# A change to a kernel

A Trainium2 kernel in raw Bass. Each change is traced through the code before it is run; then its result is given, and at the end why.

## The inputs

From the reference program:

~~~python
kernel_name = 'mk_metaformer_d2_conv_nhwc768_r4_6e9143'
~~~

The reference program's inputs, by name, type and shape:

~~~text
x: float32 [8, 16, 16, 192]
L0_conv_w_qkv: float32 [576, 192]
L0_conv_b_qkv: float32 [576]
L0_conv_w_proj: float32 [192, 192]
L0_conv_b_proj: float32 [192]
L0_ffn_Wg: float32 [32, 192]
L0_ffn_e_bias: float32 [32]
L0_ffn_W_gate_up: float32 [32, 192, 928]
L0_ffn_W_down: float32 [32, 464, 192]
L0_ffn_Wsg: float32 [192, 928]
L0_ffn_Wsu: float32 [192, 928]
L0_ffn_Wsd: float32 [928, 192]
L1_conv_Wq: float32 [192, 192]
L1_conv_bq: float32 [192]
L1_conv_Wk: float32 [192, 192]
L1_conv_bk: float32 [192]
L1_conv_Wv: float32 [192, 192]
L1_conv_bv: float32 [192]
L1_conv_Wo: float32 [192, 192]
L1_conv_bo: float32 [192]
L1_ffn_norm1_w: float32 [192]
L1_ffn_w_qkv: float32 [192, 288]
L1_ffn_w_out: float32 [192, 192]
L1_ffn_norm2_w: float32 [192]
L1_ffn_w_router: float32 [192, 16]
L1_ffn_w_gate_up: float32 [16, 192, 768]
L1_ffn_w_down: float32 [16, 384, 192]
~~~

## The kernel

This version passes the check below. Parts that the changes do not touch are left out, as marked.

~~~python
from contextlib import ExitStack
import numpy as np
import concourse.bass as bass
from concourse import mybir
P = 128
B, IMG, C = 8, 16, 192
NT = B * IMG * IMG // P
TOK = NT * P
NH, HD = 12, 16
WIN = 7
KC, KP, KH = 2, C // 2, C - P
E0, I0, IS0, TOP0, CAP = 32, 464, 928, 6, 48
SLOT = 64
NPAIR = E0 // 2
DC0 = 4
DP0 = I0 // DC0
SC = IS0 // DP0
# ... lines 18 to 35 left out
CF = {}
CB = {}
def _lay(table, items):
    at = 0
# ... lines 40 to 47 left out
def constants():
# ... lines 49 to 51 left out
    def put(arr, table, name, val):
        at, n = table[name]
# ... lines 54 to 96 left out
        self.last_of_tile = {}
        for t, width, k0, kw, pieces, mask in kinds:
# ... lines 99 to 102 left out
        self.batches = []
# ... lines 104 to 107 left out
        self.batch_of = {u: b for b, us in enumerate(self.batches) for u in us}
        self.by_dve = (self.n + 1) // 2
        self.by_act = self.n // 2
NEIGH = Attention([(0, 2, 0, KW0, [(0, P, 0), (P, KW0 - P, 1)], ("mask_n", 0)),
                   (1, 2, 2 * P - KW0, KW0, [(0, KW0 - P, 2), (KW0 - P, P, 1)], ("mask_n", 2 * KW0))])
WINDOW = Attention([(0, 4, 0, P, [(0, P, 0)], ("mask_w", 0)),
                    (1, 4, P, P, [(0, P, 1)], ("mask_w", 0))])
CAUSAL = Attention([(0, 4, 0, P, [(0, P, 0)], ("mask_c0", 0)),
# ... lines 116 to 118 left out
def build(nc, d, out):
    ctx = ExitStack()
    with ctx:
# ... lines 122 to 127 left out
        def cst(name):
            at, n = CF[name]
            return cf[:, at:at + n]
        def cstb(name, off=0, n=None):
            at, m = CB[name]
            return cb[:, at + off:at + off + (n if n is not None else m - off)]
# ... lines 134 to 139 left out
        wqkv = sb("wqkv", [KP, KC, 3 * C])
        wproj = sb("wproj", [KP, KC, C])
# ... lines 142 to 150 left out
        R = sb("R", [P, E1 * (GU1 + DN1)])
# ... lines 152 to 154 left out
        def carve(words, at_end):
            if at_end:
                high[0] -= words
                start = high[0]
            else:
                start = low[0]
                low[0] += words
            assert low[0] <= high[0], (low, high)
            return R[:, start:start + words]
# ... lines 164 to 167 left out
        wsd = carve(SC * C, False).rearrange("p (c f) -> p c f", c=SC)
# ... lines 169 to 174 left out
        xn = carve(2 * C, True).rearrange("p (t c) -> p t c", t=2)
        xnT_all = carve(KC * 2 * P, True).rearrange("p (k t) -> p k t", k=KC)
        xnT = xnT_all[0:KP, :, :]
        qk_parts = carve(4 * NH * P // 2, True).bitcast(BF16).rearrange("p (r s e) -> p r s e", s=8, e=HD)
        qkT = carve(2 * NH * P, True).bitcast(BF16).rearrange("p (h t) -> p h t", h=2 * NH)
        v_sb = carve(3 * NH * HV, True).rearrange("p (v h e) -> p v h e", v=3, h=NH)
        probs = carve(3 * 512, True).rearrange("p (b k) -> p b k", b=3)
        probsT = carve(4 * 512, True).rearrange("p (b k) -> p b k", b=4)
# ... lines 183 to 188 stand in the diff
                  .rearrange("p (e s) -> p e s", e=E0) for t in range(2)]
        hT_words = carve(SC * 2 * P, True)
        hT = hT_words[0:DP0, :].rearrange("p (c t) -> p c t", c=SC)
        comb_s = hT_words.bitcast(BF16).rearrange("p (t j k) -> p t j k", t=2, j=NPAIR)
        neg_max = sb("neg_max", [P, 4, 4])
        rden = sb("rden", [P, 2, NH])
# ... lines 195 to 199 left out
        sig = sb("sig", [P, 2, E0])
# ... lines 201 to 203 left out
        mask = sb("mask", [P, 2, E0])
        mask_b = sb("mask_b", [P, 2, E0], BF16)
        before0 = sb("before0", [P, E0], BF16)
        tokinfo = sb("tokinfo", [P, 2, 3], BF16)
        wsum = sb("wsum", [P, 2, 2])
        pos = sb("pos", [P, 2, E0])
# ... lines 210 to 213 left out
        scratch = sb("scratch", [P, 16])
# ... lines 215 to 240 left out
        place_i = sb("place_i", [P, 2], I32)
        places = sb("places", [P, NSORT])
        place_f = sb("place_f", [P, 2])
        tile_n = sb("tile_n", [P, NSORT])
# ... lines 245 to 251 stand in the diff
        sorted_x = nc.dram_tensor("sorted_x", [NSORT * P, ROW1], F32)
        token_y = nc.dram_tensor("token_y", [2 * TOK + 2 * P, C], F32)
        rows0_t = rows0[:, :].rearrange("(i t p) c -> i p t c", t=2, p=P)
        S = {}
        def s(name):
            if name not in S:
                S[name] = sem(name)
            return S[name]
        def per_image(a, name):
            return {"scores": a.n, "max": a.n, "exp": a.n, "pt": a.n, "pv": 2 * NB, "pta": a.by_act, "ptd": a.by_dve,
                    "read": 2, "norm": 2, "ot": 2, "den": 2, "qkT": 4 if a is CAUSAL else 6, "qkTa": 3,
                    "qkTd": 1 if a is CAUSAL else 3, "qkv": 2 if a is CAUSAL else 3,
                    "v": 0 if a is CAUSAL else 1}.get(name, 1)
        def psem(name):
            return s(f"att_{name}")
        def count(a, name, i, k):
# ... lines 268 to 270 left out
            before = B * per_image(NEIGH, name) + (per_image(WINDOW, name) if a is CAUSAL else 0)
            return i * turn + (before + k)
        def await_(eng, a, name, i, k):
            eng.wait_ge(psem(name), count(a, name, i, k))
# ... lines 275 to 312 left out
        def k_ap(a, h, k0, kw):
            return qkT[:, NH + (h // REP if a is CAUSAL else h), k0:k0 + kw]
        def v_ap(a, h, vt):
            return v_causal[:, vt, h // REP, :] if a is CAUSAL else v_sb[:, vt, h, :]
        def piece_cols(pieces, width):
# ... lines 318 to 326 stand in the diff
                q, k = q[1:], k[1:]
            return order
        def run(steps):
            for step in steps:
                step()
        def split_qk(a, i, link):
            nq, nk = 2 * NH, 2 * qk_rows(a, 0)[2]
# ... lines 334 to 339 left out
            def first():
                await_(nc.vector, a, "read", i, 2)
                if a is WINDOW and not isinstance(i, int):
                    await_(nc.vector, CAUSAL, "qkT", i - 1, per_image(CAUSAL, "qkT"))
                link(nc.vector.tensor_copy(one(2, 0), f))
            def last():
                link.inc(nc.vector.tensor_tensor(one(0, 5), f[:, 0:nq], one(0, 1), ALU.subtract))
                link(nc.vector.tensor_tensor(one(1, 4), f[:, nq:nq + nk], one(1, 1), ALU.subtract))
# ... lines 348 to 351 left out
            def places_k():
                nc.vector.tensor_copy(part(1, 3, 2, 2), part(1, 0).to_broadcast([P, nk, 2, HD]))
                nc.vector.tensor_copy(part(1, 2, 2, 5), part(1, 1).to_broadcast([P, nk, 2, HD]))
                nc.vector.tensor_copy(one(1, 6), one(1, 4)).then_inc(psem("parts"), 1)
            return [first,
# ... lines 357 to 365 stand in the diff
                        row = k0 + h0 - NH + h if is_k else q0 + h0 + h
                        ins = nc.tensor.transpose(bank[:, :].bitcast(BF16)[:, (h * 2 + t) * P:(h * 2 + t + 1) * P],
# ... lines 368 to 386 stand in the diff
                    ins = nc.tensor.matmul(bank[:, g * kw:(g + 1) * kw], q_ap(h, t), k_ap(a, h, k0, kw),
                                           start=False, stop=(g == len(heads) - 1))
                ins.then_inc(psem("scores"), 1)
# ... lines 390 to 395 stand in the diff
                    else:
                        await_(pe, a, "pta", i, u // 2)
                for (c0, _, _), at in piece_cols(pieces, len(heads)):
                    for g in range(len(heads)):
                        ins = nc.tensor.transpose(PT[u % 2][:, at + g * P:at + (g + 1) * P],
                                                  probs[:, u % 3, g * kw + c0:g * kw + c0 + P], ident)
                ins.then_inc(psem("pt"), 1)
            def pv(b):
                us = a.batches[b]
                t, width, pieces = a.groups[us[0]][0], len(a.groups[us[0]][1]), a.groups[us[0]][4]
                if b == 0:
                    await_(pe, a, "qkTa", i, per_image(a, "qkTa"))
                    await_(pe, a, "qkTd", i, per_image(a, "qkTd"))
                if b == 0 and a is not CAUSAL:
                    await_(pe, a, "v", i, 1)
                for u in us:
                    await_(pe, a, "pta" if u % 2 else "ptd", i, u // 2 + 1)
                for k, ((_, _, vt), at) in enumerate(piece_cols(pieces, width)):
                    for u in us:
                        for g, h in enumerate(a.groups[u][1]):
                            j, col = h % 4, (h // 4) * P
                            ins = nc.tensor.matmul(OB[t][j * HV:(j + 1) * HV, col:col + P], v_ap(a, h, vt),
                                                   probsT[:, u % 4, at + g * P:at + (g + 1) * P],
                                                   start=(k == 0), stop=(k == len(pieces) - 1))
                ins.then_inc(psem("pv"), 1)
            def denominators(t):
                await_(pe, a, "ot", i, t + 1)
                for b in range(NB):
                    ins = nc.tensor.transpose(OB[t][:, b * P:(b + 1) * P], oT[:, t, b * P:(b + 1) * P], ident)
                ins.then_inc(psem("den"), 1)
# ... lines 426 to 451 stand in the diff
            _, heads, _, _, pieces, _ = a.groups[u]
            w = len(heads) * P
            if all(n == P for _, n, _ in pieces):
                return copy(probsT[:, u % 4, 0:len(pieces) * w], PT[u % 2][:, 0:len(pieces) * w])
            for (_, n, _), at in piece_cols(pieces, len(heads)):
                ins = copy(probsT[0:n, u % 4, at:at + w], PT[u % 2][0:n, at:at + w])
            return ins
        def attention_dve(dve, a, i, link, between={}):
            def copy_pt(u):
                await_(dve, a, "pt", i, u + 1)
                if u >= 4:
                    await_(dve, a, "pv", i, a.batch_of[u - 4] + 1)
                copies_pt(nc.vector.tensor_copy, a, u).then_inc(psem("ptd"), 1)
            def normalise(t):
                await_(dve, a, "den", i, t + 1)
                ov = OB[t][:, 0:NH * HV].rearrange("p (h e) -> p h e", e=HV)
                link(nc.vector.reciprocal(rden[:, t, :], ov[:, :, HD]))
                nc.vector.tensor_tensor(o_sb[:, t, :].rearrange("p (h e) -> p h e", e=HD), ov[:, :, 0:HD],
                                        rden[:, t, :].unsqueeze(2).to_broadcast([P, NH, HD]), ALU.mult)\
                    .then_inc(psem("norm"), 1)
            for u in range(a.n + 2):
                if u < a.n:
                    _, heads, _, kw, _, _ = a.groups[u]
# ... lines 475 to 493 stand in the diff
            for u in range(a.n + 2):
                if u in before:
                    before[u]()
                if u < a.n:
                    _, heads, _, kw, _, _ = a.groups[u]
                    await_(act, a, "max", i, u + 1)
                    if u >= 3:
# ... lines 501 to 507 stand in the diff
                    v = u - 2
                    await_(act, a, "pt", i, v + 1)
# ... lines 510 to 517 stand in the diff
                .then_inc(psem("oTc"), 1)
        def qk_copies_act(act, a, i):
            def step(n, h0, heads, bank):
                await_(act, a, "qkT", i, n + 1)
                nc.scalar.activation(qkT[:, h0:h0 + heads, :].rearrange("p h t -> p (h t)"),
                                     bank[:, :].bitcast(BF16)[:, 0:heads * 256], ACT.Copy,
                                     scale=float(HD) ** -0.5).then_inc(psem("qkTa"), 1)
            return [lambda n=n, g=g: step(n, *g[1:]) for n, g in enumerate(head_groups(a)) if not g[0]]
        def qk_copies_dve(dve, a, i):
            def step(n, h0, heads, bank):
                await_(dve, a, "qkT", i, n + 1)
                nc.vector.tensor_copy(qkT[:, h0:h0 + heads, :].rearrange("p h t -> p (h t)"),
                                      bank[:, :].bitcast(BF16)[:, 0:heads * 256]).then_inc(psem("qkTd"), 1)
            return [lambda n=n, g=g: step(n, *g[1:]) for n, g in enumerate(head_groups(a)) if g[0]]
        def transpose_rows(rows, first, second):
            nc.tensor.transpose(M0[:, first:first + P], rows[:, 0:P], ident)
            for k in range(2):
                ins = nc.tensor.matmul(M0[half(k), second:second + P], rows[:, P:C], ident, start=True, stop=True)
# ... lines 536 to 565 stand in the diff
            for t, bank in qk_banks(a):
                await_(dve, a, "qkv", i, t + 1)
                nc.vector.tensor_tensor(qk.rearrange("p (s t h) e -> p s t (h e)", s=2, t=2)[:, :, t, :],
                                        bank[:, 0:2 * C].rearrange("p (s n) -> p s n", s=2),
                                        brow[:, 0:2 * C].rearrange("p (s n) -> p s n", s=2), ALU.add)\
                    .then_inc(psem("read"), 1)
            await_(dve, a, "qkv", i, 3)
# ... lines 573 to 579 left out
        def turns(eng, n, body, first=0):
# ... lines 581 to 585 left out
        def image_x(i):
            return x_all[:, bass.ds(2 * i, 2), :]
        def two(psum_cols):
            return psum_cols.rearrange("p (t c) -> p t c", t=2)
# ... lines 590 to 614 left out
        BACK = 4
# ... lines 616 to 618 left out
        def _(sp):
# ... lines 620 to 622 left out
            sp.dma_start(wqkv[:, :, :], chunked(d["L0_conv_w_qkv"])).then_inc(s("wqkv_loaded"), 16)
            sp.dma_start(brow[:, :], d["brow0"]).then_inc(s("wqkv_loaded"), 16)
            sp.dma_start(y0_words[:, 0:NCB], d["cb"]).then_inc(s("cb_loaded"), 16)
            sp.dma_start(wproj[:, :, :], chunked(d["L0_conv_w_proj"])).then_inc(s("wproj_loaded"), 16)
# ... lines 627 to 630 left out
            sp.dma_start(wsd[:, :, :], d["shared_dn"].rearrange("p (c n) -> p c n", c=SC)).then_inc(s("wsd_loaded"), 16)
# ... lines 632 to 637 left out
            for dst, src in ((wqkvf, chunked(d["L1_ffn_w_qkv"])), (wof, chunked(d["L1_ffn_w_out"])),
                             (norm_w, d["norm_w"]), (wr1, chunked(d["L1_ffn_w_router"]))):
                sp.dma_start(dst[:, :, :], src).then_inc(s("wf_loaded"), 16)
# ... lines 641 to 648 left out
            sp.wait_ge(s("a_done"), B + 1)
            for dst, src in ((wqkv, chunked(d["L1_conv_w"])), (wproj, chunked(d["L1_conv_Wo"])), (brow, d["brow1"])):
                sp.dma_start(dst[:, :] if len(dst.shape) == 2 else dst[:, :, :], src).then_inc(s("wc_loaded"), 16)
# ... lines 652 to 660 left out
            sp.wait_ge(s("b_y"), NPAIR // 2)
# ... lines 662 to 674 left out
            for b in range(BACK):
                n0, n1 = b * NT // BACK, (b + 1) * NT // BACK
                for k in range(2):
                    sp.dma_start(y_back[:, k, n0:n1, :], ty[k][:, n0:n1, :]).then_inc(s(f"back{b}"), 16)
# ... lines 679 to 684 left out
        def _(pool):
            def root(link, src, eps):
                link(nc.gpsimd.tensor_tensor(rstd[:, :], src, cst("neg")[:, eps:eps + 2], ALU.add))
                return nc.gpsimd.tensor_tensor(rstd[:, :], rstd[:, :], cst("neg")[:, 0:2], ALU.pow)
# ... lines 689 to 711 left out
            pool.wait_ge(s("b_rows_rest"), 16 * (NPAIR - 2))
# ... lines 713 to 715 left out
            def c_root(link, name, k, src, eps):
                pool.wait_ge(s(name), k)
                root(link, src, eps).then_inc(s("c_rstd"), 1)
# ... lines 719 to 756 left out
            with pool.Fori(0, NSORT // 2) as n:
                pool.wait_ge(s("f_yc"), n + 2)
                nc.gpsimd.tensor_tensor(scratch[:, 9:10], cst("back"), cst("back"), ALU.add).then_inc(s("f_go"), 1)
                for r in range(2):
                    pool.indirect_dma_start(out=token_y[:, :],
                                            out_offset=bass.IndirectOffsetOnAxis(place_i[:, r:r + 1], 0),
                                            in_=y_f[:, r, :], in_offset=None).then_inc(s("f_stored"), 16)
                pool.wait_ge(s("f_go"), n + 1)
        @block.scalar
# ... lines 766 to 778 stand in the diff
                act.wait_ge(s("a_logits"), i + 1)
                nc.scalar.activation(expl[:, :, :], two(M1[:, 0:2 * E0]), ACT.Exp, scale=-1.0).then_inc(s("a_expl"), 1)
                for g in range(GP):
                    act.wait_ge(s("a_gu"), GP * i + g + 1)
                    if g >= 3:
# ... lines 784 to 789 stand in the diff
            def b_rows(jj):
                act.wait_ge(s("b_xT"), jj + 1)
                nc.scalar.activation(xsT[:, :, :, :], M0[:, :].rearrange("p (r k t) -> p r k t", r=2, k=KC),
                                     ACT.Copy).then_inc(s("b_xTc"), 1)
            act.wait_ge(s("b_rows_first"), 16 * 2)
            nc.scalar.activation(xs[:, :, :], slot_rows[:, 0:2, 0:C], ACT.Copy).then_inc(s("b_x"), 1)
            b_rows(0)
            def b_body(jj, more):
                for r in range(2):
                    act.wait_ge(s(f"b_gu{r}"), 2 * jj + 1)
                    nc.scalar.activation(h_sb[:, r, :], (S0, O0)[r][:, 0:I0], ACT.Silu).then_inc(s(f"b_silu{r}"), 1)
# ... lines 801 to 803 left out
                nc.scalar.activation(hTs[0:DP0, 0, :], PT[0][0:DP0, :], ACT.Copy).then_inc(s("b_hTc0"), 1)
            turns(act, NPAIR // 2, b_body)
            def c_copy(k):
                act.wait_ge(s("c_xT"), k)
                copy_pair(xnT).then_inc(s("c_xTc"), 1)
# ... lines 809 to 839 left out
            def f_rows(n):
                act.wait_ge(s("f_xT"), n + 2)
                nc.scalar.activation(xsT[0:KP, :, :, :], M0[0:KP, :].rearrange("p (r k t) -> p r k t", r=2, k=KC),
                                     ACT.Copy).then_inc(s("f_xTc"), 1)
            f_rows(0)
            def f_body(n, more):
# ... lines 846 to 850 left out
                nc.scalar.activation(hTs[:, 0, 0:FF], PT[0][:, 0:FF], ACT.Copy).then_inc(s("f_hTc0"), 1)
# ... lines 852 to 855 left out
        def _(dve):
# ... lines 857 to 868 left out
            for n, (name, by) in enumerate(ahead):
                nc.vector.memset(scratch[:, n + 1:n + 2], 0.0).then_inc(s(name), by)
            def a_norm(link, i, k):
                return (lambda: ln_stats(link, i, s("a_var")),
                        lambda: (dve.wait_ge(s("a_rstd"), k), ln_apply(xn, i).then_inc(s("a_xn"), 1)))
# ... lines 874 to 883 left out
            nc.vector.tensor_copy(empty[:, :, C], cst("place")[:, NT:NT + 2]).then_inc(s("set"), 1)
            dve.wait_ge(s("wqkv_loaded"), 32)
            conv_qkv_dve(dve, NEIGH, brow, 0)
            run(split_qk(NEIGH, 0, link))
            link.end()
            dve.wait_ge(s("set"), 1)
            nc.vector.memset(onehot[0][:, :, :], 0.0)
            nc.vector.memset(onehot[1][:, :, :], 0.0)
            run(qk_copies_dve(dve, NEIGH, 0))
            dve.wait_ge(s("x1_loaded"), 16)
            def a_tail(link, i):
                dve.wait_ge(s("a_shared"), i + 1)
# ... lines 896 to 914 stand in the diff
                ln_apply(row0, i).then_inc(s("a_tn"), 1)
                if more:
                    conv_qkv_dve(dve, NEIGH, brow, i + 1)
                    run(split_qk(NEIGH, i + 1, link))
                dve.wait_ge(s("a_expl"), i + 1)
                if first:
# ... lines 921 to 935 left out
                nc.vector.tensor_copy(mask_b[:, :, :], mask[:, :, :]).then_inc(s("a_mask"), 1)
                link(nc.vector.tensor_tensor(expl[:, :, :], sig[:, :, :], mask[:, :, :], ALU.mult))
                link(nc.vector.tensor_reduce(wsum[:, :, 0], expl[:, :, :], AX, ALU.add))
                link(nc.vector.tensor_scalar(wsum[:, :, 0], wsum[:, :, 0], 1e-20, None, ALU.add))
                link(nc.vector.reciprocal(wsum[:, :, 1], wsum[:, :, 0]))
                for t in range(2):
# ... lines 942 to 961 stand in the diff
                    a_tail(link, i)
                elif not first:
                    link.end()
            a_body(0, True, True)
            turns(dve, B, a_body, first=1)
            nc.vector.scalar_tensor_tensor(ids_f[:, :], ids_acc[:, :, 0], float(P), ids_acc[:, :, 1], ALU.mult, ALU.add)\
# ... lines 968 to 979 left out
            def b_body(jj, more):
# ... lines 981 to 987 left out
                nc.vector.tensor_copy(hTs[0:DP0, 1, :], PT[1][0:DP0, :]).then_inc(s("b_hTc1"), 1)
# ... lines 989 to 993 left out
                nc.vector.memset(scratch[:, 14:15], 0.0).then_inc(s("b_yc"), 1)
# ... lines 995 to 1002 left out
            dve.wait_ge(s("b_rows_rest"), 16 * (NPAIR - 2))
# ... lines 1004 to 1014 left out
            def c_norm(i, k):
                dve.wait_ge(s("c_rstd"), k)
                ln_apply(xn, i).then_inc(s("c_xn"), 1)
# ... lines 1018 to 1025 left out
            def c_body(i, more):
                link = Links(dve, s("c_link"), i, LINKS["C"])
                link.base = link.base + C_FIRST
                await_(dve, WINDOW, "proj", i, 1)
# ... lines 1030 to 1033 left out
                nc.vector.memset(scratch[:, 13:14], 0.0).then_inc(s("c_u"), 1)
# ... lines 1035 to 1041 left out
                rms(0, xn, 4 * i + 3).then_inc(s("c_xn"), 1)
                nq = 15 * HD
                for t, bank in ((0, S0), (1, S1)):
                    await_(dve, CAUSAL, "qkv", i, t + 1)
                    raw = bank[:, 0:nq].rearrange("p (h e) -> p h e", e=HD)
                    q0, k0, nk = qk_rows(CAUSAL, t)
                    for wait, dst, tab in ((link.inc, rope_c, "cos"), (link, rope_s, "sin")):
                        wait(nc.vector.tensor_tensor(dst, raw, cst(tab)[:, t * HD:(t + 1) * HD].unsqueeze(1)
# ... lines 1050 to 1057 left out
                    nc.vector.tensor_copy(v_causal[:, t, :, 0:HD],
                                          bank[:, nq:nq + NKV * HD].rearrange("p (h e) -> p h e", e=HD))\
                        .then_inc(psem("read"), 1)
# ... lines 1061 to 1070 left out
                await_(dve, CAUSAL, "proj", i, 1)
                link(nc.vector.tensor_tensor(u_sb[:, :, :], u_sb[:, :, :], two(M1[:, 0:2 * C]), ALU.add))
                nc.vector.memset(scratch[:, 13:14], 0.0).then_inc(s("c_u"), 1)
# ... lines 1074 to 1167 left out
            def f_body(n, more, first=False):
# ... lines 1169 to 1173 left out
                nc.vector.scalar_tensor_tensor(places[:, bass.ds(2 * n, 2)], place_f[:, :], float(TOK), xf[:, :, C],
                                               ALU.mult, ALU.add).then_inc(s("f_place"), 1)
# ... lines 1176 to 1181 left out
                nc.vector.tensor_copy(hTs[:, 1, 0:FF], PT[1][:, 0:FF]).then_inc(s("f_hTc1"), 1)
# ... lines 1183 to 1188 left out
                nc.vector.tensor_copy(y_f[:, :, :], two(M1[:, 0:2 * C])).then_inc(s("f_yc"), 1)
            f_body(0, True, True)
            turns(dve, NSORT // 2, f_body, first=1)
            for b in range(BACK):
                dve.wait_ge(s(f"back{b}"), 32)
                n0, n1 = b * NT // BACK, (b + 1) * NT // BACK
                for k in range(2):
# ... lines 1196 to 1199 left out
                    if k == 0:
                        dve.wait_ge(s("g_link"), n1)
        @block.tensor
        def _(pe):
            pe.wait_ge(s("cf_loaded"), 16)
# ... lines 1205 to 1217 stand in the diff
            pe.wait_ge(s("shared_loaded"), 16)
# ... lines 1219 to 1229 stand in the diff
                        rows = rows_of(k, 0)
# ... lines 1231 to 1243 stand in the diff
                                rows, at = rows_of(k, part), (2 * g + c) * DP0
                                ins = nc.tensor.matmul(GATE[g % 3][part][0:DP0, c * 256:(c + 1) * 256],
# ... lines 1246 to 1282 stand in the diff
                pe.wait_ge(s("b_x"), jj + 1)
                for r in range(2):
                    ins = transpose_rows(xs[:, r, :], r * 256, r * 256 + P)
                ins.then_inc(s("b_xT"), 1)
            def b_gate_up(jj):
                for r in range(2):
# ... lines 1289 to 1291 left out
                    banks = ((S0, S1), (O0, O1))[r]
# ... lines 1293 to 1329 left out
            pe.wait_ge(s("b_done"), LINKS["B"] * (NPAIR // 2))
            pe.wait_ge(s("wc_loaded"), 16 * 3)
            pe.wait_ge(s("wf_loaded"), 16 * 4)
            def c_comb(i, t):
                pe.wait_ge(s("c_onehot"), 2 * i + t + 1)
                for j in range(NPAIR):
                    for k0, k1 in (((0, 2), (2, 3)) if j == 0 else ((2, 3), (0, 2))):
                        ins = nc.tensor.matmul(COMB[t][:, 0:(k1 - k0) * C], comb_s[:, t, j, :],
                                               y0_all[:, j, k0:k1, :].rearrange("p s c -> p (s c)"),
                                               start=(j == 0 and k0 == 0), stop=(j == NPAIR - 1 and k0 == 0))
                ins.then_inc(s("c_comb"), 1)
            def c_norm(src, k):
                pe.wait_ge(*src)
                transpose_pair(pe, xn).then_inc(s("c_xT"), 1)
                pe.wait_ge(s("c_xTc"), k)
# ... lines 1345 to 1351 stand in the diff
            def c_body(i, more):
                if more:
                    c_comb(i + 1, 0)
                c_norm((s("c_xn"), 2 * i + 2), 3 * i + 2)
                for t, bank in ((0, S0), (1, S1)):
                    for k in range(KC):
                        ins = nc.tensor.matmul(bank[:, 0:18 * HD], xnT[:, k, t * P:(t + 1) * P], wqkvf[:, k, :],
                                               start=(k == 0), stop=(k == KC - 1))
                    ins.then_inc(psem("qkv"), 1)
                if more:
                    c_comb(i + 1, 1)
                transpose_qk(pe, CAUSAL, i)
# ... lines 1364 to 1370 stand in the diff
                project(pe, CAUSAL, wof, i)
                if more:
                    transpose_qk(pe, WINDOW, i + 1)
                pe.wait_ge(s("c_mr"), i + 1)
# ... lines 1375 to 1389 left out
            tri, ones = cstb("tri"), cstb("ones")
# ... lines 1391 to 1393 left out
            nc.tensor.matmul(T1[:, 0:E1], ones, before_all[:, NT, :], start=True, stop=True).then_inc(s("e_pos"), 1)
# ... lines 1395 to 1495 left out
~~~

## The check

Each version is built for the chip and then run in the instruction-level simulator with its race detector on. The run must end, and the outputs must be finite and agree with the reference within bounds. A version can fail by a data race, a semaphore race, a deadlock, NaN or inf, wrong values, a read of memory that it has not written, or a refusal by the build. The simulator fills memory that was never written with NaN and refuses most reads of bytes that still belong to an earlier tile.

## Change 1, to the kernel above

~~~diff
--- before.py
+++ after.py
@@ -183,6 +183,7 @@
         o_sb = carve(2 * C, True).rearrange("p (t c) -> p t c", t=2)
         oT = carve(2 * NB * P, True).rearrange("p (t c) -> p t c", t=2)
         row0 = carve(2 * (C + E0), True).rearrange("p (t c) -> p t c", t=2)
+        headT = carve(KC * 2 * P, True).rearrange("p (k t) -> p k t", k=KC)[0:KP, :, :]
         y0_words = carve(NPAIR * 3 * C // 2, True)
         y0_all = y0_words.bitcast(BF16).rearrange("p (j s c) -> p j s c", j=NPAIR, s=3)
         onehot = [y0_words[:, t * E0 * SLOT // 2:(t + 1) * E0 * SLOT // 2].bitcast(BF16)
@@ -245,7 +246,12 @@
         y_back = R[:, 0:2 * NT * C].rearrange("p (k n c) -> p k n c", k=2, n=NT)
         BK = [ctx.enter_context(nc.psum_tensor(f"bank{j}", [P, 512], F32)) for j in range(8)]
         S0, S1, T0, T1, O0, O1, M0, M1 = BK
-        SCORE, PT, OB, COMB = [S0, S1, M0, M1], [T0, T1], [O0, O1], [T0, M1]
+        PT, OB, COMB = [T0, T1], [O0, O1], [T0, M1]
+        def score_banks(a):
+            return [S0, S1, M0] if a is NEIGH else [S0, S1, M0, M1]
+        def score_bank(a, u):
+            return score_banks(a)[u % len(score_banks(a))]
+        POS, IDS = 2 * C, 2 * C + 2 * E0
         GATE = [(T0, T1), (O0, O1), (S0, S1)]
         GP = SC // 2
         rows0 = nc.dram_tensor("rows0", [TOK, C + E0], F32)
@@ -318,9 +324,10 @@
             order = sorted(range(len(pieces)), key=lambda c: -pieces[c][1])
             return [(pieces[c], k * width * P) for k, c in enumerate(order)]
         def head_groups(a):
-            q = [(False, h, 4, (S0, S1, O0)[n]) for n, h in enumerate(range(0, NH, 4))]
+            qb, kb = ((S0, O0, T0), (S1, O1, T1)) if a is NEIGH else ((S0, S1, O0), (T0, T1, O1))
+            q = [(False, h, 4, qb[n]) for n, h in enumerate(range(0, NH, 4))]
             k = [(True, NH, NKV, T1)] if a is CAUSAL else \
-                [(True, NH + h, 4, (T0, T1, O1)[n]) for n, h in enumerate(range(0, NH, 4))]
+                [(True, NH + h, 4, kb[n]) for n, h in enumerate(range(0, NH, 4))]
             order = []
             while q or k:
                 order += q[:1] + k[:1]
@@ -357,9 +364,10 @@
                     lambda: link(nc.vector.tensor_tensor(f, f, one(2, 0), ALU.subtract)),
                     lambda: link(nc.vector.tensor_copy(one(2, 1), f)),
                     last, places_q, places_k]
-        def transpose_qk(pe, a, i):
+        def transpose_qk(pe, a, i, bank_free=lambda n: None):
             await_(pe, a, "parts", i, 1)
-            for is_k, h0, heads, bank in head_groups(a):
+            for n, (is_k, h0, heads, bank) in enumerate(head_groups(a)):
+                bank_free(n)
                 for h in range(heads):
                     for t in range(2):
                         q0, k0, _ = qk_rows(a, t)
@@ -368,19 +376,22 @@
                                                   qk_parts[:, row, :, :].rearrange("p s e -> p (s e)"), cstb("identb"))
                 ins.then_inc(psem("qkT"), 1)
         def attention_pe(pe, a, i, routed=None, extra={}):
+            late = 4 if a is NEIGH else 3
+            def fill(key):
+                if key in extra:
+                    extra[key]()
             def scores(u):
                 t, heads, k0, kw, _, (mname, moff) = a.groups[u]
-                if u >= 4:
-                    await_(pe, a, "exp", i, u - 3)
-                if u == 2 and a is NEIGH:
-                    pe.wait_ge(s("a_done"), i + 1)
+                banks = len(score_banks(a))
+                if u >= banks:
+                    await_(pe, a, "exp", i, u - banks + 1)
                 if u == 3 and routed is not None:
                     pe.wait_ge(s("c_expl"), routed)
                 if u < 2 or heads[0] % 4 == 0:
                     n = max(heads[0] // 4, u % 2 if u < 2 else 0) + 1
                     await_(pe, a, "qkTa", i, n)
                     await_(pe, a, "qkTd", i, min(n, per_image(a, "qkTd")))
-                bank = SCORE[u % 4]
+                bank = score_bank(a, u)
                 nc.tensor.matmul(bank[:, 0:len(heads) * kw], cstb("identb"), cstb(mname, moff, len(heads) * kw),
                                  start=True, stop=False)
                 for g, h in enumerate(heads):
@@ -390,6 +401,9 @@
             def transposes(u):
                 t, heads, k0, kw, pieces, _ = a.groups[u]
                 await_(pe, a, "exp", i, u + 1)
+                if u == 0 and a is NEIGH:
+                    await_(pe, a, "qkTa", i, per_image(a, "qkTa"))
+                    await_(pe, a, "qkTd", i, per_image(a, "qkTd"))
                 if u >= 2:
                     if u % 2 == 0:
                         await_(pe, a, "ptd", i, u // 2)
@@ -426,26 +440,32 @@
             for u in range(a.n + 3):
                 if u < a.n:
                     scores(u)
-                if u in extra:
-                    extra[u]()
+                fill(u)
                 if 2 <= u < a.n + 2:
                     transposes(u - 2)
-                if u >= 3 and u - 3 == a.batches[a.batch_of[u - 3]][-1]:
-                    pv(a.batch_of[u - 3])
-                if u == a.last_of_tile[0] + 5:
+                fill((u, "transposed"))
+                for b, us in enumerate(a.batches):
+                    if u == min(us[-1] + late, a.n + 2):
+                        pv(b)
+                if u == a.last_of_tile[0] + late + 2:
                     denominators(0)
+            fill("weighted")
             denominators(1)
+            fill("turned")
             for t in range(2):
                 await_(pe, a, "norm", i, t + 1)
                 for k in range(KC):
                     ins = nc.tensor.transpose(M0[0:KP, k * 256 + t * P:k * 256 + (t + 1) * P],
                                               o_sb[:, t, :].rearrange("p (f k) -> p k f", k=KC)[:, k, :], ident)
             ins.then_inc(psem("oT"), 1)
+            fill("normalised")
+        def projected(a):
+            return T0 if a is NEIGH else M1
         def project(pe, a, w, i):
             await_(pe, a, "oTc", i, 1)
             for t in range(2):
                 for k in range(KC):
-                    ins = nc.tensor.matmul(M1[:, t * C:(t + 1) * C], xnT[:, k, t * P:(t + 1) * P], w[:, k, :],
+                    ins = nc.tensor.matmul(projected(a)[:, t * C:(t + 1) * C], xnT[:, k, t * P:(t + 1) * P], w[:, k, :],
                                            start=(k == 0), stop=(k == KC - 1))
             ins.then_inc(psem("proj"), 1)
         def copies_pt(copy, a, u):
@@ -475,19 +495,19 @@
                     await_(dve, a, "scores", i, u + 1)
                     g = len(heads)
                     nc.vector.tensor_reduce(neg_max[:, u % 4, 0:g],
-                                            SCORE[u % 4][:, 0:g * kw].rearrange("p (g k) -> p g k", g=g),
+                                            score_bank(a, u)[:, 0:g * kw].rearrange("p (g k) -> p g k", g=g),
                                             AX, ALU.max, negate=True).then_inc(psem("max"), 1)
                 if 2 <= u < a.n + 2 and u % 2 == 0:
                     copy_pt(u - 2)
                 if u in between:
                     between[u]()
-                if u == a.last_of_tile[0] + 5:
+                if u == a.last_of_tile[0] + (6 if a is NEIGH else 5):
                     normalise(0)
             for u in range(a.n + 2, 12):
                 if u in between:
                     between[u]()
             normalise(1)
-        def attention_act(act, a, i, before={}):
+        def attention_act(act, a, i, before={}, last=lambda: None):
             def gather_o(t):
                 await_(act, a, "pv", i, NB * (t + 1))
                 nc.scalar.activation(oT[:, t, :], OB[t][:, 0:NB * P], ACT.Copy).then_inc(psem("ot"), 1)
@@ -501,7 +521,7 @@
                         await_(act, a, "pt", i, u - 2)
                     for g in range(len(heads)):
                         ins = nc.scalar.activation(probs[:, u % 3, g * kw:(g + 1) * kw],
-                                                   SCORE[u % 4][:, g * kw:(g + 1) * kw], ACT.Exp,
+                                                   score_bank(a, u)[:, g * kw:(g + 1) * kw], ACT.Exp,
                                                    bias=neg_max[:, u % 4, g:g + 1])
                     ins.then_inc(psem("exp"), 1)
                 if u >= 2 and u % 2 == 1:
@@ -510,8 +530,9 @@
                     if v >= 4:
                         await_(act, a, "pv", i, a.batch_of[v - 4] + 1)
                     copies_pt(lambda dst, src: nc.scalar.activation(dst, src, ACT.Copy), a, v).then_inc(psem("pta"), 1)
-                if u == a.last_of_tile[0] + 4:
+                if u == a.last_of_tile[0] + (5 if a is NEIGH else 4):
                     gather_o(0)
+            last()
             gather_o(1)
             await_(act, a, "oT", i, 1)
             nc.scalar.activation(xnT[:, :, :], M0[0:KP, :].rearrange("p (k t) -> p k t", k=KC), ACT.Copy)\
@@ -536,30 +557,31 @@
             return ins
         def rows_of(k, t):
             return slice(0, P) if k == 0 else half(t)
-        def transpose_pair(pe, src):
+        def transpose_pair(pe, src, bank=M0):
             for t in range(2):
                 for k in range(KC):
-                    ins = nc.tensor.transpose(M0[0:KP, k * 256 + t * P:k * 256 + (t + 1) * P],
+                    ins = nc.tensor.transpose(bank[0:KP, k * 256 + t * P:k * 256 + (t + 1) * P],
                                               src[:, t, 0:C].rearrange("p (f k) -> p k f", k=KC)[:, k, :], ident)
             return ins
-        def copy_pair(dst):
-            return nc.scalar.activation(dst[:, :, :], M0[0:KP, :].rearrange("p (k t) -> p k t", k=KC), ACT.Copy)
+        def copy_pair(dst, bank=M0):
+            return nc.scalar.activation(dst[:, :, :], bank[0:KP, :].rearrange("p (k t) -> p k t", k=KC), ACT.Copy)
         def qk_banks(a):
             return enumerate((S0, S1) if a is NEIGH else (T1, M1))
-        def conv_qkv_pe(pe, a, w, i):
+        def conv_qk_pe(pe, a, src, w, i):
             for t, bank in qk_banks(a):
                 for k in range(KC):
-                    ins = nc.tensor.matmul(bank[:, 0:2 * C], xnT[:, k, t * P:(t + 1) * P], w[:, k, 0:2 * C],
+                    ins = nc.tensor.matmul(bank[:, 0:2 * C], src[:, k, t * P:(t + 1) * P], w[:, k, 0:2 * C],
                                            start=(k == 0), stop=(k == KC - 1))
                 ins.then_inc(psem("qkv"), 1)
+        def conv_v_pe(pe, a, src, w, i):
             for t in range(2):
                 for k in range(KC):
-                    ins = nc.tensor.matmul(OB[t][:, 0:C], xnT[:, k, t * P:(t + 1) * P], w[:, k, 2 * C:3 * C],
+                    ins = nc.tensor.matmul(OB[t][:, 0:C], src[:, k, t * P:(t + 1) * P], w[:, k, 2 * C:3 * C],
                                            start=(k == 0), stop=(k == KC - 1))
             if a is NEIGH:
                 n = KW0 - P
                 for k in range(KC):
-                    ins = nc.tensor.matmul(O0[0:n, C:2 * C], xnT[:, k, P - n:P], w[:, k, 2 * C:3 * C],
+                    ins = nc.tensor.matmul(O0[0:n, C:2 * C], src[:, k, P - n:P], w[:, k, 2 * C:3 * C],
                                            start=(k == 0), stop=(k == KC - 1))
             ins.then_inc(psem("qkv"), 1)
         def conv_qkv_dve(dve, a, brow, i):
@@ -766,13 +788,11 @@
         def _(act):
             def a_head(i, k):
                 act.wait_ge(s("a_xT"), k)
-                copy_pair(xnT).then_inc(s("a_xTc"), 1)
+                copy_pair(headT, S0).then_inc(s("a_xTc"), 1)
             a_head(0, 1)
             run(qk_copies_act(act, NEIGH, 0))
             def a_body(i, more):
-                attention_act(act, NEIGH, i)
-                if more:
-                    a_head(i + 1, i + 2)
+                attention_act(act, NEIGH, i, last=lambda: a_head(i + 1, i + 2))
                 act.wait_ge(s("a_tT"), i + 1)
                 nc.scalar.activation(xnT_all[:, :, :], M0[:, :].rearrange("p (k t) -> p k t", k=KC), ACT.Copy)\
                     .then_inc(s("a_tTc"), 1)
@@ -784,6 +804,7 @@
                         act.wait_ge(s("a_h"), GP * i + g - 2)
                     nc.scalar.activation(probs[0:DP0, g % 3, :], GATE[g % 3][0][0:DP0, :], ACT.Silu)\
                         .then_inc(s("a_silu"), 1)
+                nc.scalar.activation(scratch[:, 12:13], cst("neg")[:, 0:1], ACT.Exp)
                 if more:
                     run(qk_copies_act(act, NEIGH, i + 1))
             turns(act, B, a_body)
@@ -896,19 +917,23 @@
                 link(nc.vector.tensor_tensor(image_x(i), image_x(i), two(M0[:, 0:2 * C]), ALU.add))
                 dve.wait_ge(s("a_ids"), i + 1)
                 link(nc.vector.tensor_tensor(ids_acc[:, :, :], ids_acc[:, :, :],
-                                             M1[:, 64:64 + 3 * NPAIR].rearrange("p (j n) -> p j n", n=3), ALU.add))
+                                             M1[:, IDS:IDS + 3 * NPAIR].rearrange("p (j n) -> p j n", n=3), ALU.add))
                 link(nc.vector.tensor_scalar(tokinfo[:, :, 0], tokinfo[:, :, 0], 2.0, None, ALU.add))
                 nc.vector.memset(scratch[:, 15:16], 0.0).then_inc(s("a_done"), 1)
             def a_body(i, more, first=False):
                 link = Links(dve, s("a_link"), i, LINKS["A"])
                 link.base = link.base + (A_FIRST if first else A_FIRST - A_TAIL)
-                between = {} if first else {1: lambda: a_tail(link, i - 1)}
+                between = {}
                 if more:
                     between.update(zip((4, 6), a_norm(link, i + 1, 2 * i + 2)))
+                else:
+                    between[6] = lambda: nc.vector.memset(scratch[:, 11:12], 0.0).then_inc(s("a_xn"), 1)
                 between[8] = lambda: add_bias(link, i)
                 attention_dve(dve, NEIGH, i, link, between)
+                if not first:
+                    a_tail(link, i - 1)
                 await_(dve, NEIGH, "proj", i, 1)
-                link(nc.vector.tensor_tensor(image_x(i), image_x(i), two(M1[:, 0:2 * C]), ALU.add))
+                link(nc.vector.tensor_tensor(image_x(i), image_x(i), two(T0[:, 0:2 * C]), ALU.add))
                 ln_stats(link, i, s("a_var"))
                 dve.wait_ge(s("a_rstd"), 2 * i + (3 if more else 2))
                 dve.wait_ge(s("row_stored"), 16 * i + 16)
@@ -942,20 +967,22 @@
                     ins = nc.vector.tensor_scalar(row0[:, t, C:C + E0], expl[:, t, :], wsum[:, t, 1:2], 2.5,
                                                   ALU.mult, ALU.mult)
                 ins.then_inc(s("a_row"), 1)
+                link(nc.vector.tensor_scalar(sig[:, :, :], mask[:, :, :], -4096.0, 4096.0, ALU.mult, ALU.add))
                 for g in range(GP):
                     dve.wait_ge(s("a_silu"), GP * i + g + 1)
                     nc.vector.tensor_tensor(hT[:, 2 * g:2 * g + 2, :].rearrange("p c t -> p (c t)"), probs[0:DP0, g % 3, :],
                                             GATE[g % 3][1][0:DP0, :], ALU.mult).then_inc(s("a_h"), 1)
+                    if g == 1:
+                        dve.wait_ge(s("a_pos"), i + 1)
+                        link(nc.vector.tensor_tensor(pos[:, :, :], two(M1[:, POS:POS + 2 * E0]), sig[:, :, :], ALU.add))
+                    if g in (1, 2):
+                        t = g - 1
+                        nc.vector.tensor_tensor(onehot[t][:, :, 0:CAP],
+                                                cst("iota_slot").unsqueeze(1).to_broadcast([P, E0, CAP]),
+                                                pos[:, t, :].unsqueeze(2).to_broadcast([P, E0, CAP]), ALU.is_equal)\
+                            .then_inc(s("a_onehot"), 1)
                 if more:
                     run(qk_copies_dve(dve, NEIGH, i + 1))
-                link(nc.vector.tensor_scalar(sig[:, :, :], mask[:, :, :], -4096.0, 4096.0, ALU.mult, ALU.add))
-                dve.wait_ge(s("a_pos"), i + 1)
-                link(nc.vector.tensor_tensor(pos[:, :, :], two(M1[:, 0:2 * E0]), sig[:, :, :], ALU.add))
-                for t in range(2):
-                    ins = nc.vector.tensor_tensor(onehot[t][:, :, 0:CAP],
-                                                  cst("iota_slot").unsqueeze(1).to_broadcast([P, E0, CAP]),
-                                                  pos[:, t, :].unsqueeze(2).to_broadcast([P, E0, CAP]), ALU.is_equal)
-                ins.then_inc(s("a_onehot"), 1)
                 for t in range(2):
                     link(nc.vector.tensor_tensor(before0[:, :], before0[:, :], mask_b[:, t, :], ALU.add))
                 if not more:
@@ -1205,13 +1232,14 @@
             pe.wait_ge(s("wqkv_loaded"), 32)
             def a_head(i):
                 pe.wait_ge(s("a_xn"), i + 1)
-                transpose_pair(pe, xn).then_inc(s("a_xT"), 1)
-                pe.wait_ge(s("a_xTc"), i + 1)
-                conv_qkv_pe(pe, NEIGH, wqkv, i)
+                transpose_pair(pe, xn, S0).then_inc(s("a_xT"), 1)
             a_head(0)
+            pe.wait_ge(s("a_xTc"), 1)
+            conv_qk_pe(pe, NEIGH, headT, wqkv, 0)
+            conv_v_pe(pe, NEIGH, headT, wqkv, 0)
             pe.wait_ge(s("set"), 1)
             transpose_qk(pe, NEIGH, 0)
-            attention_pe(pe, NEIGH, 0)
+            attention_pe(pe, NEIGH, 0, None, {(NEIGH.n, "transposed"): lambda: a_head(1)})
             pe.wait_ge(s("wproj_loaded"), 16)
             project(pe, NEIGH, wproj, 0)
             pe.wait_ge(s("router_loaded"), 16 * 2)
@@ -1219,11 +1247,15 @@
             pe.wait_ge(s("wsd_loaded"), 16)
             def a_body(i, more):
                 if more:
-                    a_head(i + 1)
+                    pe.wait_ge(s("a_xTc"), i + 2)
+                    conv_qk_pe(pe, NEIGH, headT, wqkv, i + 1)
                 pe.wait_ge(s("a_tn"), i + 1)
                 for t in range(2):
                     ins = transpose_rows(row0[:, t, 0:C], t * P, 256 + t * P)
                 ins.then_inc(s("a_tT"), 1)
+                if more:
+                    conv_v_pe(pe, NEIGH, headT, wqkv, i + 1)
+                pe.wait_ge(s("a_done"), i + 1)
                 pe.wait_ge(s("a_tTc"), i + 1)
                 for t in range(2):
                     for k in range(KC):
@@ -1231,13 +1263,7 @@
                         ins = nc.tensor.matmul(M1[:, t * E0:(t + 1) * E0], xnT_all[rows, k, t * P:(t + 1) * P],
                                                wg0[rows, k, :], start=(k == 0), stop=(k == KC - 1))
                 ins.then_inc(s("a_logits"), 1)
-                for g in range(GP):
-                    if g == 1 and more:
-                        await_(pe, NEIGH, "v", i + 1, 1)
-                    if g == 2 and more:
-                        await_(pe, NEIGH, "read", i + 1, 2)
-                    if g >= 3:
-                        pe.wait_ge(s("a_h"), GP * i + g - 2)
+                def gates(g):
                     for k in range(KC):
                         for c in range(2):
                             for part in range(2):
@@ -1246,37 +1272,64 @@
                                                        wsgu[rows, 2 if k else part, at:at + DP0], xnT_all[rows, k, :],
                                                        start=(k == 0 and c == 0), stop=(k == 1 and c == 1))
                     ins.then_inc(s("a_gu"), 1)
-                pe.wait_ge(s("a_mask"), i + 1)
-                tri, ones = cstb("tri"), cstb("ones")
-                nc.tensor.matmul(M1[:, 0:E0], tri, mask_b[:, 0, :], start=True, stop=False)
-                nc.tensor.matmul(M1[:, 0:E0], ones, before0[:, :], start=False, stop=True)
-                nc.tensor.matmul(M1[:, E0:2 * E0], tri, mask_b[:, 1, :], start=True, stop=False)
-                nc.tensor.matmul(M1[:, E0:2 * E0], ones, mask_b[:, 0, :], start=False, stop=False)
-                nc.tensor.matmul(M1[:, E0:2 * E0], ones, before0[:, :], start=False, stop=True)\
-                    .then_inc(s("a_pos"), 1)
-                pe.wait_ge(s("a_h"), GP * i + GP)
-                if more:
-                    transpose_qk(pe, NEIGH, i + 1)
-                def shared_down(t):
-                    for c in range(SC):
-                        ins = nc.tensor.matmul(M0[:, t * C:(t + 1) * C], hT[:, c, t * P:(t + 1) * P], wsd[0:DP0, c, :],
-                                               start=(c == 0), stop=(c == SC - 1))
-                    return ins
-                shared_down(0)
-                def rest():
-                    shared_down(1).then_inc(s("a_shared"), 1)
-                    pe.wait_ge(s("a_onehot"), i + 1)
-                    for j in range(NPAIR):
+                def positions():
+                    pe.wait_ge(s("a_mask"), i + 1)
+                    tri, ones = cstb("tri"), cstb("ones")
+                    at = M1[:, POS:POS + E0]
+                    nc.tensor.matmul(at, tri, mask_b[:, 0, :], start=True, stop=False)
+                    nc.tensor.matmul(at, ones, before0[:, :], start=False, stop=True)
+                    at = M1[:, POS + E0:POS + 2 * E0]
+                    nc.tensor.matmul(at, tri, mask_b[:, 1, :], start=True, stop=False)
+                    nc.tensor.matmul(at, ones, mask_b[:, 0, :], start=False, stop=False)
+                    nc.tensor.matmul(at, ones, before0[:, :], start=False, stop=True).then_inc(s("a_pos"), 1)
+                def slot_ids(j0, j1):
+                    for j in range(j0, j1):
                         for t in range(2):
-                            ins = nc.tensor.matmul(M1[:, 64 + 3 * j:67 + 3 * j],
+                            ins = nc.tensor.matmul(M1[:, IDS + 3 * j:IDS + 3 * j + 3],
                                                    onehot[t][:, 2 * j:2 * j + 2, :].rearrange("p a b -> p (a b)"),
                                                    tokinfo[:, t, :], start=(t == 0), stop=(t == 1))
-                    ins.then_inc(s("a_ids"), 1)
-                if more:
-                    attention_pe(pe, NEIGH, i + 1, None, {1: rest})
-                    project(pe, NEIGH, wproj, i + 1)
-                else:
-                    rest()
+                    if j1 == NPAIR:
+                        ins.then_inc(s("a_ids"), 1)
+                def shared_down(n0, n1):
+                    for n in range(n0, n1):
+                        t, c = divmod(n, SC)
+                        ins = nc.tensor.matmul(M1[:, t * C:(t + 1) * C], hT[:, c, t * P:(t + 1) * P], wsd[0:DP0, c, :],
+                                               start=(c == 0), stop=(c == SC - 1))
+                    if n1 == 2 * SC:
+                        ins.then_inc(s("a_shared"), 1)
+                gates(0)
+                if more:
+                    await_(pe, NEIGH, "v", i + 1, 1)
+                gates(1)
+                positions()
+                if more:
+                    await_(pe, NEIGH, "read", i + 1, 2)
+                gates(2)
+                pe.wait_ge(s("a_h"), GP * i + 1)
+                gates(3)
+                if more:
+                    transpose_qk(pe, NEIGH, i + 1, lambda n: pe.wait_ge(s("a_h"), GP * i + (3, 3, 2, 2, 4, 4)[n]))
+                pe.wait_ge(s("a_onehot"), 2 * i + 2)
+                slot_ids(0, NPAIR // 2)
+                if not more:
+                    pe.wait_ge(s("a_h"), GP * i + GP)
+                    slot_ids(NPAIR // 2, NPAIR)
+                    shared_down(0, 2 * SC)
+                    return
+                n = NEIGH.n
+                attention_pe(pe, NEIGH, i + 1, None, {
+                    0: lambda: slot_ids(NPAIR // 2, NPAIR),
+                    1: lambda: shared_down(0, 4),
+                    (4, "transposed"): lambda: shared_down(4, 5),
+                    (6, "transposed"): lambda: shared_down(5, 6),
+                    (8, "transposed"): lambda: shared_down(6, 7),
+                    (10, "transposed"): lambda: shared_down(7, 8),
+                    (n, "transposed"): lambda: a_head(i + 2),
+                    (n + 1, "transposed"): lambda: shared_down(8, 11),
+                    "weighted": lambda: shared_down(11, 13),
+                    "turned": lambda: shared_down(13, 15),
+                    "normalised": lambda: shared_down(15, 16)})
+                project(pe, NEIGH, wproj, i + 1)
             turns(pe, B, a_body)
             pe.wait_ge(s("a_done"), B + 1)
             def b_rows(jj):
@@ -1345,7 +1398,8 @@
             c_comb(0, 0)
             c_comb(0, 1)
             c_norm((s("c_xn"), 1), 1)
-            conv_qkv_pe(pe, WINDOW, wqkv, 0)
+            conv_qk_pe(pe, WINDOW, xnT, wqkv, 0)
+            conv_v_pe(pe, WINDOW, xnT, wqkv, 0)
             transpose_qk(pe, WINDOW, 0)
             attention_pe(pe, WINDOW, 0)
             project(pe, WINDOW, wproj, 0)
@@ -1364,7 +1418,8 @@
                 def next_qkv():
                     c_norm((s("c_xn"), 2 * i + 3), 3 * i + 3)
                     await_(pe, CAUSAL, "qkTa", i, 3)
-                    conv_qkv_pe(pe, WINDOW, wqkv, i + 1)
+                    conv_qk_pe(pe, WINDOW, xnT, wqkv, i + 1)
+                    conv_v_pe(pe, WINDOW, xnT, wqkv, i + 1)
                 def banks_read():
                     await_(pe, WINDOW, "v", i + 1, 1)
                 attention_pe(pe, CAUSAL, i, None, {1: next_qkv, 2: banks_read} if more else {})
~~~

### Trace

1. The hunks, in order.
 - `headT` is carved from `R`, 2*2*128 = 512 words, sliced to KP = 96 partitions; `y0_words` and later carves shift.
 - NEIGH scores rotate over S0, S1, M0; `POS` = 384, `IDS` = 448, both used in M1.
 - `head_groups` gives NEIGH banks q (S0,O0,T0), k (S1,O1,T1); `transpose_qk` gains `bank_free`.
 - `attention_pe` gets `late`, `fill` and new waits on `qkTa`/`qkTd`; its `a_done` wait goes.
 - NEIGH `project` goes to T0; DVE and ACT use `score_bank`, later `normalise(0)` and `gather_o(0)`, and `last`.
 - `transpose_pair`/`copy_pair` take a bank; `conv_qkv_pe` splits in two.
 - ACT: `a_head` runs inside attention through S0 and `headT`; a dummy Exp writes scratch column 12.
 - DVE: ids are read at `IDS`, `a_tail` follows attention, a dummy `a_xn` increment appears, positions and onehot move among the gates, `a_onehot` counts two per image.
 - PE: phase A is reordered and `shared_down` writes M1. The WINDOW calls are split.

2. Head pipeline. Does `a_head(B)` hang? PE's last attention is in `a_body(B-2)`, where `a_head(i + 2)` waits `a_xn` >= B+1. DVE's last body has no next norm, but `between[6]` increments `a_xn` by memset. ACT calls `a_head(i+1, i+2)` in every image and PE issues `a_xT` as often: once in attention 0, then B-1 times, plus the initial one, B+1 in all. At image 0, `conv_qk_pe(..., i + 1)` waits `a_xTc` >= 2, reached by the second copy. Closed.

3. Is S0 free for that head? With 12 groups, S0 holds u = 0, 3, 6, 9. PE issues the head at u = 12 after `transposes(10)`, whose `await_(pe, a, "exp", i, u + 1)` needs exp 11, so exp 9 has been read. For the last image, gates(2) reuses S0 only after `a_tTc`, which ACT posts after its head copy. Closed.

4. Batches and denominators. NB = 3 and batches are pairs of groups, if the count `2 * NB` is taken as six batches. `min(us[-1] + 4, 14)` places them at u = 5, 7, 9, 11, 13, 14. ACT's `gather_o(0)` at u = 10 needs pv 3, issued at PE u = 9. PE's `denominators(0)` at 5+6 = 11 needs that gather; DVE's `normalise(0)` comes at u = 11. DVE's copy 8 at u = 10 needs pv 3 too. No cycle.

5. Bank reuse at `transpose_qk`. The NEIGH order is S0, S1, O0, O1, T0, T1 and the `a_h` offsets are (3,3,2,2,4,4). Gate 2 holds S, gate 1 holds O, gates 0 and 3 hold T: each offset covers the last gate on its bank. SC = 928/116 = 8, so GP = 4. Scores u = 0 waits for copy 1 of each side (S0), u = 1 for copy 2 (S1). `transposes(0)` waits for all the copies before T0. Closed.

6. Does PE wait on DVE in a ring inside the gates? `positions()` waits `a_mask`, which needs `a_expl` and thus `a_logits`, issued before. DVE waits `a_pos` at g = 1, after gates(0), gates(1) and positions were issued. gates(3) waits one `a_h`. `a_onehot` is incremented for t = 0 and 1, and `2 * i + 2` is both. Closed.

7. M1 accumulation groups. The Trainium skill's PSUM page says a `first_mm` matmul clears the written bits of the whole 2 KiB bank on the quadrants it writes, so interleaved groups in one bank and quadrant that both use `first_mm` lose sums. Do ids and shared_down interleave? `slot_ids(0, 8)` precedes attention, `slot_ids(8, 16)` is at fill 0, and `shared_down(0, 4)` first starts at fill 1. NEIGH scores and projection no longer use M1. Within `shared_down`, t = 0 ends at n = 7 before t = 1 starts at n = 8. Columns: 0:384 down, 384:448 positions, 448:496 ids, inside 512. Closed.

8. Who reads the shared result? PE now has `ins = nc.tensor.matmul(M1[:, t * C:(t + 1) * C], hT[:, c, ...` and then `ins.then_inc(s("a_shared"), 1)`. DVE's `a_tail` runs `dve.wait_ge(s("a_shared"), i + 1)` and its next line, printed as unchanged context, is `link(nc.vector.tensor_tensor(image_x(i), image_x(i), two(M0[:, 0:2 * C]), ALU.add))`. In `a_tail` the same hunk edits only the ids read, to `M1[:, IDS:...]`. So the producer moved to M1 and the consumer still reads M0.

9. What is in M0 there? For image 0, its tail runs in DVE body 1, after attention 1. M0 last received score u = 11 and then the `oT` transposes `M0[0:KP, k * 256 + t * P:...]`; PE's a_shared increment ("normalised") follows those transposes. Partitions 0 to 95 hold image 1's transposed attention output; partitions 96 to 127 hold scores or older data. For image B-1, whose body has no following attention, M0 holds the `transpose_rows` of `row0`. In no image does M0 hold the shared expert's sum. Nothing else reads M1 columns 0:384 for that sum in the printed lines. The residual `x_all` of every image is therefore wrong.

10. Is the result finite? M0's 128 partitions were written over all 512 columns by `transpose_rows` in body 0, before the first tail, and later by scores. So the stale values are finite and were written.

11. Could M0 be a race? Earlier PE writes precede `a_shared` in PE order. While another image follows, the next M0 write, `transpose_rows`, waits `a_tn`, after the tail. ACT reads M0 for `oTc` with nothing ordering it against DVE's read in the tail: two reads, no data hazard, though the PSUM page says reads against reads on one bank can collide on the chip. If the simulator's detector counts that, a bank conflict could be met first; the printed lines do not show that it does.

12. Remaining places. `before0` is updated after `a_pos`, so PE has read it. `tokinfo` and the onehots are overwritten after `a_ids`. hT's next write follows the tail's `a_shared` wait. T0's projection is read before `a_tn`, so gates(0) is safe. PE's `a_done` wait is satisfied by a tail that precedes `proj` on DVE. The 512-word growth cannot be summed, since GU1 and DN1 are left out.

13. Forecast. The certain fault is the a_tail read of M0 while shared_down writes M1: every image's shared expert output is replaced by unrelated finite data, so wrong values are forecast. The possible fault is the unordered ACT and DVE reads of M0, ranked below it.

Verdict before the run: it gives wrong values (chance of passing: 4 in 100).

### Result

The version failed with a data race.

~~~text
PsumBankConflict: PSUM bank conflict (core 0): DVE READ(bank6) and the earlier Activation READ(bank6) both use PSUM bank 6, partitions 0-31, and nothing orders them: the earlier instruction is Activation instruction #94 and engine DVE is only synchronized with Activation instructions through #93.
Prior Instruction I-753 : ACT Activation wait:S[att_oT]>=R[Activation_tmp_750] out=[dt.float32@R_set+32896:[[33792, 96], [1, 512]]] in=[dt.float32@bank6_set:[[512, 96], [1, 512]], 0, 1, 0] func=ActivationFunctionType.Copy  update:S[att_oTc]++1
Current Instruction I-1682 : DVE TensorTensor out=[dt.float32@x_all_set:R[DVE_tmp_1691][[3072, 128], [1, 384]]] in=[dt.float32@x_all_set:R[DVE_tmp_1691][[3072, 128], [1, 384]], dt.float32@bank6_set:[[512, 128], [1, 384]]] op=AluOpType.add  update:S[a_link]++1
~~~

## Trying a fix

Step 8 found the fault. Bank6 is M0: Activation I-753 (#94) is the `oTc` copy, DVE I-1682 the tail's add into `x_all`, ordered only through #93. `shared_down` now fills M1, so the tail must read M1; a wait alone would keep the wrong sum.

~~~diff
--- before.py
+++ after.py
@@ -915,5 +915,5 @@
             def a_tail(link, i):
                 dve.wait_ge(s("a_shared"), i + 1)
-                link(nc.vector.tensor_tensor(image_x(i), image_x(i), two(M0[:, 0:2 * C]), ALU.add))
+                link(nc.vector.tensor_tensor(image_x(i), image_x(i), two(M1[:, 0:2 * C]), ALU.add))
                 dve.wait_ge(s("a_ids"), i + 1)
                 link(nc.vector.tensor_tensor(ids_acc[:, :, :], ids_acc[:, :, :],
~~~

The add reads M1 after `a_shared`, when both sums are complete. The next M1 write, the logits, waits for `a_done`, and ACT reads M1 only after those logits, so no engine meets the read. Columns 0:384 stay apart from `POS` and `IDS`, and the number of links is unchanged. The remaining risk is a second fault in the reordered gates or a left-out line, hidden because the run stopped early; the traced waits make that unlikely. Chance of passing: 88 in 100.

The patched version passed the check.

The run confirms the read of M1 as the cure, with no order added and no part of the change given up; the patched version was not run on a chip. The forecast's "The next M1 write, the logits" holds only while another image follows: after the last image there are no such logits, and PE passes `pe.wait_ge(s("a_done"), B + 1)` before phase B. The code shows no second place to mend.

## Why change 1 failed

The deciding rule is in the message and the Trainium skill's PSUM page: two engines on one bank and quadrant must be ordered, reads included. A wait on the same PE progress does not order the two readers against each other.

Before the change, the tail ran at `between` key 1, and PE held score 2, the first attention write to M0, behind `a_done`. ACT's later M0 reads therefore came after the tail's read. The change took that wait out of attention, to a place ahead of the logits, and put the tail after attention.

A chip would be harmed where the two reads overlap in time: that page measured ScalarE and VectorE reads raising `PSUM_COLLISION` with mostly wrong data. Without overlap the sum would still be wrong.

The trace in hindsight. Steps 11 and 13 went wrong. Step 11 found this very pair, then wrote "If the simulator's detector counts that" and "the printed lines do not show that it does". The check as printed lists a data race and does not name a bank conflict, so that hedge was true as written; but the PSUM page says reads against reads are included, which was reason enough to expect the detector to count the pair. A conflict stops the run inside phase A, before outputs are compared, so it had to rank first.

Step 11's "no data hazard" is also false on the PSUM page's measurements: colliding reads mostly return wrong data. The failing run stopped before it could test step 10's claim that the values would be finite.

Step 8 holds: the patched version changes that one operand and passes.

To carry over. When a change moves a PSUM result to another bank, check every reader of the old bank; a reader left behind can meet another engine's access there, and unordered reads of one bank and quadrant by two engines already count as a conflict, ahead of any wrong value.
